# A change to a kernel

A Trainium2 kernel in raw Bass. Each change is traced through the code before it is run; then its result is given, and at the end why.

## The kernel

This version passes the check below. Parts that the changes do not touch are left out, as marked.

~~~python
from collections import namedtuple
from contextlib import ExitStack, contextmanager
import concourse.bass as bass
from concourse import mybir
F32 = mybir.dt.float32
BF16 = mybir.dt.bfloat16
I32 = mybir.dt.int32
ALU = mybir.AluOpType
ACT = mybir.ActivationFunctionType
AX_X = mybir.AxisListType.X
P = 128
D = 128
BATCH, T = 16, 256
N = BATCH * T
NT = N // P
QT = T // P
# ... lines 17 to 20 left out
ROW, ID, WEIGHT, BLANKS = D + 2, D, D + 1, 4
TAKEN = -1e30
EXP_CENTRE = 2e-6
DI, DS, DTR, TAPS = 256, 16, 64, 4
DC = DI // P
# ... lines 26 to 36 left out
    def __init__(self, eng, sem, base=0):
        self.eng, self.sem, self.base, self.n = eng, sem, base, 0
# ... lines 39 to 47 left out
def section(nc, title, *names):
    sems = [nc.alloc_semaphore(f"{title}_{n}") for n in names]
    with ExitStack() as ctx:
        def sb(name, shape, dt=F32):
            return ctx.enter_context(nc.sbuf_tensor(f"{title}_{name}", shape, dt))
        yield namedtuple("Section", names + ("sems", "sb"))(*sems, sems, sb)
    nc.clear_and_free_semaphores(sems)
    nc.all_engine_barrier()
def rows(ap):
    return ap.rearrange("p a b -> p (a b)")
# ... lines 58 to 84 left out
def normalise(nc, g, title, src, dst, dst_t, scale_col=None, bias_col=None, pool_job=None,
              router=None, n_exp=0, disp=None, arriving=(), router_scale=None, prefetch=None, second=None, raw=False,
              table=None, beside=None):
    G = 4
    LB = 7
    RAW_ROOTS = 2
    with section(nc, title, "cols_in", "stats_done", "aggr_done", "var_ready", "std_ready", "rstd_step", "xn_ready",
                 "turned", "t_ready", "job_done", "router_in", "router_scaled", "zeroed", "logits_done", "row_in", "r2_step",
                 "r2_sqrt", "xr_ready", "centre_set", "centred", "w_ready", *ROUTE, *MIX) as s:
        W = s.sb("router", [P, max(n_exp, 1)])
# ... lines 95 to 101 left out
        cols = s.sb("norm_cols", [P, 2])
# ... lines 103 to 114 left out
        with nc.Block() as block:
# ... lines 116 to 246 left out
            def _(act):
# ... lines 248 to 261 left out
                for b in range(NT // G):
# ... lines 263 to 266 left out
                    to = dst_t[:, b * G * P:(b + 1) * G * P]
                    if scale_col is not None:
                        nc.scalar.activation(to, g.ps[:, b % LB, :], ACT.Identity, scale=cols[:, 0:1],
                                             bias=cols[:, 1:2]).then_inc(s.t_ready, 1)
# ... lines 271 to 295 left out
    c.step(v.tensor_scalar(var[:], var[:], -0.5, 1.5, ALU.mult, ALU.add))
    c.step(v.tensor_tensor(r2[:], var[:], inv[:], ALU.mult))
# ... lines 298 to 329 stand in the diff
            return 1 if ch == BESIDE + 1 else 7
        def z_bank(ch):
            return 2 if ch == BESIDE + 1 else 4
        def before(ch):
            return ch - 2 if ch == BESIDE + 2 else ch - 1
        def cols(ch):
            return slice(ch * CH, (ch + 1) * CH)
        with nc.Block() as block:
            @block.sync
            def _(sp):
# ... lines 340 to 342 left out
                for dst, src in ((f.a_neg, "m_a_log"), (f.d_col, "m_d"), (f.w_out, "m_w_out")):
                    sp.dma_start(dst[:], t[src]).then_inc(f.scan_in, 16)
                for i in range(2):
                    sp.dma_start(ybuf[NEAR + i:NEAR + i + 1, :], t["f0_const"][1 - i:2 - i, :]).then_inc(s.near_in, 16)
# ... lines 347 to 357 stand in the diff
                job.gpsimd(pool)
                pool.wait_ge(s.r_placed, 1)
                for i in range(SCATTERED_IN_FRONT):
                    if i < SCATTERED_IN_FRONT - NCH + 1:
# ... lines 362 to 366 left out
            def _(pe):
                def chunk(ch):
                    x = g.xn_t[:, cols(ch)]
                    if ch == 0:
                        pe.wait_ge(s.delta_in, 64)
                    elif ch == BESIDE + 1:
# ... lines 373 to 381 stand in the diff
                    if ch == 0:
                        pe.wait_ge(s.r_done, 1)
                    elif ch != BESIDE + 1:
                        pe.wait_ge(s.zb_done, before(ch) + 1)
# ... lines 386 to 411 left out
                chunk(BESIDE + 1)
                steps(BESIDE)
                steps(BESIDE + 1)
                chunk(BESIDE + 2)
# ... lines 416 to 427 stand in the diff
                def exponent(ch):
                    act.wait_ge(s.abs_done, ch + 1)
                    nc.scalar.activation(e[:, :, cols(ch)], e[:, :, cols(ch)], ACT.Exp,
                                         scale=-1.0).then_inc(s.exp_done, 1)
# ... lines 432 to 435 left out
                act.wait_ge(r.bias_in, 32)
                for b in range(BATCH):
                    p = b % 2
                    if b == AT_SIGMOID:
# ... lines 440 to 447 stand in the diff
                    nc.scalar.activation(rows(gate[:, p]), g.ps[:, 2 * p + 1, :], ACT.Silu).then_inc(s.gate_ready, 1)
                    for c in range(DC):
# ... lines 450 to 470 stand in the diff
                    logarithm(ch - 1)
                    if ch == BESIDE:
                        absolute(BESIDE + 2)
                act.wait_ge(f.scan_in, 48)
                nc.scalar.activation(f.a_neg[:], f.a_neg[:], ACT.Exp).then_inc(s.neg_a, 1)
                logarithm(NCH - 1)
            @block.vector
            def _(dve):
                def take(ch):
# ... lines 480 to 499 stand in the diff
                    nc.vector.scalar_tensor_tensor(out=d, in0=d, scalar=0.0, in1=e[:, :, cols(ch)],
                                                   op0=ALU.max, op1=ALU.add).then_inc(s.delta_done, 1)
                job.vector(dve)
                dve.wait_ge(s.b_out_in, 16)
# ... lines 504 to 518 left out
                give(BESIDE + 2)
                for ch in range(2, NCH - 1):
                    finish(ch)
# ... lines 522 to 541 stand in the diff
    TURN, UP0, UP1, DOWN0, DOWN1 = 0, 2, 4, 6, 7
    A_TURN, A_UP0, A_UP1 = 2, 4, 6
    GRP, SLOTS = 4, 4
# ... lines 545 to 578 stand in the diff
        def due(q):
            if q < Q_GATHER:
                return 0
            return min(2 * NT, -(-(q - Q_GATHER + 1) * 2 * NT // (Q_LAST - 4 - Q_GATHER)))
        def combined_at(q):
            return range(due(q - 3) // (2 * GRP), due(q - 2) // (2 * GRP)) if 0 <= q < NQ else range(0)
        last_groups = range(due(NQ - 3) // (2 * GRP), NGRP)
        with nc.Block() as block:
# ... lines 587 to 595 stand in the diff
                    sp.dma_start(ew[:, e % 2], t["f0_packed"][e]).then_inc(ew_in[e % 2], 16)
                def load_tokens(e):
                    if e >= 2:
                        sp.wait_ge(s.turned, e - 1)
                    sp.dma_start(exin[:, e % 2], disp[e * CAP0:(e + 1) * CAP0, :].rearrange("(t p) d -> p t d", p=P)
                                 ).then_inc(ex_in[e % 2], 16)
                def store_result(e):
# ... lines 603 to 617 stand in the diff
                    e = phase(q, DOWN1 + 2)
                    if e is not None:
# ... lines 620 to 640 stand in the diff
                    if n == 0:
                        pool.wait_ge(s.stored, NE * 16)
                    if n % (2 * GRP) == 0 and j >= SLOTS:
                        for choice in range(2):
                            pool.wait_ge(weighted[choice], j - SLOTS + 1)
# ... lines 646 to 669 stand in the diff
                    for n in range(due(q - 1), due(q)):
# ... lines 671 to 721 stand in the diff
                        if e is None:
# ... lines 723 to 747 left out
                    if e is not None and part == 1:
                        pe.wait_ge(ex_in[e % 2], (e // 2 + 1) * 16)
                        if e >= 1:
                            pe.wait_ge(s.act_done, e * FC)
                        for i in range(CT):
# ... lines 753 to 803 stand in the diff
                        act.wait_ge(s.turned, e + 1)
                        if e >= 1:
                            act.wait_ge(s.h_ready, e * FC)
                        nc.scalar.copy(ext[:], g.ps[:, E0_BANK, :]).then_inc(s.xt_ready, 1)
                    for half, offset in ((0, A_UP0), (1, A_UP1)):
# ... lines 809 to 811 left out
                        for f, at in ((2 * half, E0_BANK), (2 * half + 1, E1_BANK)):
# ... lines 813 to 815 left out
                            nc.scalar.activation(eht[:, f, :], g.ps[:, at, :], ACT.Gelu,
                                                 bias=ew[:, e % 2, B1 + f:B1 + f + 1]).then_inc(s.act_done, 1)
                def weigh(j, k):
# ... lines 819 to 821 left out
                    else:
                        act.wait_ge(s.combined, 2 * (j - 1) + k + 1)
                    for i in range(GRP):
                        ins = nc.scalar.activation(g.ps[:, weighted_bank[k], i * D:(i + 1) * D],
# ... lines 826 to 851 stand in the diff
                for j in combined_at(NQ - 1):
                    weigh(j, 1)
# ... lines 854 to 860 stand in the diff
                v.memset(g.ps[:, DA:DA + RING, :].rearrange("p k (n t) -> p (k n) t", t=T)[:, :, 0:1], 0.0
                         ).then_inc(s.zeroed, 1)
                def unit(i):
# ... lines 864 to 882 stand in the diff
                        dve.wait_ge(s.stored, e * 16)
                    v.tensor_tensor(eyo[:], g.ps[:, E1_BANK, :].rearrange("p (t d) -> p t d", d=D),
                                    ew[:, e % 2, None, B2:B2 + D].to_broadcast([P, CT, D]), ALU.add).then_inc(s.y_out, 1)
                def combine(j, k):
                    dve.wait_ge(weighted[k], j + 1)
# ... lines 888 to 907 stand in the diff
                    for k in range(2):
                        combine(j, k)
# ... lines 910 to 916 stand in the diff
        for k in range(top):
            pool.indirect_dma_start(disp, bass.IndirectOffsetOnAxis(ap=r.scat_i[:, k, i:i + 1], axis=0),
                                    src[:, i, :], None, bounds_check=disp.shape[0] - 1,
                                    oob_is_err=False).then_inc(done, 16)
ROUTE = ("r_in", "r_iota", "r_step", "r_shift", "r_exp", "r_chosen", "r_pos", "r_placed", "r_done")
def routing(nc, g, s, sb, t, title, n_exp, top, cap, first, r, banks=(1, 2), scale=None):
    E, K = n_exp, top
    LB, (POS, TOT) = 7, banks
    biased = title in ("route0", "route1")
    bias = r.bias if title == "route0" else sb("bias", [P, E])
# ... lines 927 to 962 left out
        ch = chosen[:].rearrange("p t e -> p (t e)")
# ... lines 964 to 1133 left out
    def load_tokens(sp, j):
        sp.dma_start(xin[:, j % 2, :], disp[j * P:(j + 1) * P, :]).then_inc(x_in[j % 2], 16)
# ... lines 1136 to 1224 left out
        def gated(j):
            if j >= NJ:
                return
            p = j % 2
            dve.wait_ge(s.a_ready, j + 1)
            if j >= 2:
                dve.wait_ge(s.ht_turned, j - 1)
            nc.vector.tensor_tensor(h[:, p, :], g.ps[:, 4 * p + 2, 0:H1], a[:, p, :], ALU.mult).then_inc(s.h_ready, 1)
# ... lines 1233 to 1259 left out
def layer1(nc, g, t, m_out):
    with ExitStack() as c:
# ... lines 1262 to 1266 left out
        disp = nc.dram_tensor("disp1", (TILES1 * P, D), F32, kind="Internal").ap()
        ybuf = nc.dram_tensor("ybuf1", (TILES1 * P, D), F32, kind="Internal").ap()
# ... lines 1269 to 1271 left out
        r.scattered, r.weights_in = m.scattered, m.weights_in
        w13 = c.enter_context(nc.sbuf_tensor("grouped_w13", [P, E1, 2 * H1], F32))
        w2 = c.enter_context(nc.sbuf_tensor("grouped_w2", [P, E1, len(H1_CUTS) * D], F32))
# ... lines 1275 to 1292 left out
def layer3(nc, g, t, out):
    with ExitStack() as c:
# ... lines 1295 to 1298 left out
        disp = nc.dram_tensor("disp3", (E3 * CAP3, ROW), F32, kind="Internal").ap()
        ybuf = nc.dram_tensor("ybuf3", (N, D), F32, kind="Internal").ap()
        r.r2 = c.enter_context(nc.sbuf_tensor("factor3", [P, NT], F32))
        r.row = None
        gated_and_experts(nc, g, t, out, disp, ybuf, r)
def gated_and_experts(nc, g, t, out, disp, ybuf, r):
    EC = EG // P
# ... lines 1306 to 1310 left out
    FIRST = 31
    HELD = 3
    GRP = 4
    NGRP = NT // GRP
    RESULTS = FIRST + NC + 5
    S_BANK, U_BANK, Z_BANK, V_BANK, O_BANK, TY_BANK, H_BANK = 0, 1, 2, 3, 4, 5, 6
# ... lines 1317 to 1323 left out
        bu = s.sb("bu", [P, EC])
# ... lines 1325 to 1332 left out
        ex_in, ew_in, stored = (s.ex_in0, s.ex_in1, s.ex_in2), (s.ew_in0, s.ew_in1), (s.stored0, s.stored1)
# ... lines 1334 to 1377 left out
                def load_tokens(e):
                    if e >= HELD:
                        for p in range(2):
                            sp.wait_ge(stored[p], landed(p, e - HELD + 1))
                    sp.dma_start(exin[:, e % HELD], disp[e * CAP3:(e + 1) * CAP3, :].rearrange("(t p) d -> p t d", p=P)
                                 ).then_inc(ex_in[e % HELD], 16)
# ... lines 1384 to 1664 left out
                def gated(b):
                    dve.wait_ge(s.o_ready, b + 1)
                    dve.wait_ge(s.u_done, b + 1)
                    if b >= 1:
                        dve.wait_ge(s.f_ready, b)
                    vv.tensor_tensor(rows(gt[:]), g.ps[:, O_BANK, :], rows(ut[:, b % 2]), ALU.mult).then_inc(s.g_ready, 1)
# ... lines 1671 to 1727 left out
    CH = 512
    NCH = N // CH
    EARLY, PB = 2, 4
    y = sb("p_y", [P, 2, 2, CH])
    rem = sb("p_rem", [P, 2, 2, CH])
# ... lines 1733 to 1735 left out
        for ch in range(NCH):
# ... lines 1737 to 1747 left out
        for ch in range(NCH - PB, NCH):
# ... lines 1749 to 1751 left out
        for ch in range(NCH):
# ... lines 1753 to 1781 left out
        for ch in range(NCH):
# ... lines 1783 to 1796 left out
        def high(ch):
            act.wait_ge(s.p_yq, ch + 1)
            act.wait_ge(s.p_yk, ch + 1)
            if ch >= PB:
                act.wait_ge(stored[ch % PB], ch // PB * 32)
            nc.scalar.copy(parts[:, ch % PB, 0:6:5], y[:, ch % 2]).then_inc(s.p_high, 1)
# ... lines 1803 to 1807 left out
        for ch in range(NCH):
# ... lines 1809 to 1816 left out
def attention(nc, g, title, prologue, project, wv, bv, wo, bo, q_parts, k_parts, causal, scale, moe=None, disp=None,
              ybuf=None, r=None, dense=None):
    PAIRS = HEADS // 2
# ... lines 1820 to 1822 left out
    RING = 4
# ... lines 1824 to 1826 left out
    W = 3 * P if causal else 2 * T
# ... lines 1828 to 1833 left out
    GRP = 4
    NGRP = NT // GRP
    NCH = N // 512
# ... lines 1837 to 1913 left out
        pr = s.sb("pr", [P, RING, 2, W])
# ... lines 1915 to 2319 left out
def dense_experts(nc, g, s, sb, t):
# ... lines 2321 to 2324 left out
    H_BANK, A_BANK, Y_BANK, T_BANK, Z_BANK = 0, 4, 5, 6, 7
# ... lines 2326 to 2431 left out
    def scalar(act):
# ... lines 2433 to 2442 left out
        def gelu(e, half):
            if e >= 1 and half == 0:
                act.wait_ge(s.f_y, e)
            for f in (2 * half, 2 * half + 1):
                act.wait_ge(s.f_up, e * FC + f + 1)
                nc.scalar.activation(ht[:, f, :], g.ps[:, H_BANK + f, :], ACT.Gelu,
                                     bias=w[:, e % 2, B1 + f:B1 + f + 1]).then_inc(s.f_act, 1)
# ... lines 2450 to 2508 left out
def layer0(nc, g, t, x_in):
    with ExitStack() as l:
        n = (E0 - FIRST_MLP0) * CAP0
# ... lines 2512 to 2522 stand in the diff
        r.w = l.enter_context(nc.sbuf_tensor("w0", [P, 2, NT], F32))
        r.r2 = l.enter_context(nc.sbuf_tensor("factor0", [P, NT], F32))
        r.row = t["f0_norm"].to_broadcast([P, D])
        r.bias = l.enter_context(nc.sbuf_tensor("router_bias0", [P, E0], F32))
        r.bias_in = m.bias_in
        f = Names()
        f.scan_in = m.scan_in
        f.a_neg = l.enter_context(nc.sbuf_tensor("a_neg", [P, DC, DS], F32))
        f.d_col = l.enter_context(nc.sbuf_tensor("d_col", [P, DC], F32))
        f.w_out = l.enter_context(nc.sbuf_tensor("w_out_m", [P, DC, D], F32))
        with ExitStack() as c:
            f.bc = c.enter_context(nc.sbuf_tensor("b_conv", [P, DC], F32))
            f.w = c.enter_context(nc.sbuf_tensor("w_in_sb", [P, 2 * DI], F32))
            f.wk = c.enter_context(nc.sbuf_tensor("w_taps", [P, TAPS, DI], F32))
            def weights(sp):
                sp.dma_start(r.bias[:], t["f0_router_b"].to_broadcast([P, E0])).then_inc(m.bias_in, 16)
                sp.dma_start(f.bc[:], t["m_b_conv"]).then_inc(m.bias_in, 16)
# ... lines 2540 to 2546 stand in the diff
                pool.wait_ge(m.taps_scaled, 1)
# ... lines 2548 to 2555 stand in the diff
            return ctx.enter_context(nc.sbuf_tensor(name, shape, dt))
        g = Names()
        g.ps = ctx.enter_context(nc.psum_tensor("banks", [P, 8, 512], F32))
# ... lines 2559 to 2561 left out
        g.xn_t = sb("xn_t", [P, N])
        g.ident = sb("ident", [P, P])
        g.ident_b = sb("ident_b", [P, P], BF16)
        g.ones_b = sb("ones_b", [P, P], BF16)
        g.before = sb("before", [P, P], BF16)
# ... lines 2567 to 2579 left out
def layouts(i):
    import numpy as np
    def c(a):
        return np.ascontiguousarray(a)
    def cols(a):
        return c(np.asarray(a).reshape(-1, P).T)
    o = {"x": c(np.asarray(i["L0_attn_inputs"]).reshape(N, D))}
    w_x = np.asarray(i["L0_attn_W_x"])
    o["m_w_in"] = c(i["L0_attn_W_in"])
# ... lines 2589 to 2595 stand in the diff
    o["m_d"] = cols(i["L0_attn_D"])
    o["m_w_out"] = c(np.asarray(i["L0_attn_W_out"]).reshape(DC, P, D).transpose(1, 0, 2))
# ... lines 2598 to 2611 left out
    w1, w2, w3, gate = (np.concatenate([np.asarray(i["L1_ffn_" + k]), np.asarray(i["L1_ffn_new_" + k])])
# ... lines 2613 to 2646 left out
    w_in, b_in = np.asarray(i["L3_attn_W_in"]), np.asarray(i["L3_attn_b_in"])
# ... lines 2648 to 2669 left out
~~~

## The check

Each version is built for the chip and then run in the instruction-level simulator with its race detector on. The run must end, and the outputs must be finite and agree with the reference within bounds. A version can fail by a data race, a semaphore race, a deadlock, NaN or inf, wrong values, a read of memory that it has not written, or a refusal by the build. The simulator fills memory that was never written with NaN and refuses most reads of bytes that still belong to an earlier tile. The race detector takes semaphore waits and drains, with what follows from them, as order. Queue order serves between TensorE's matmuls and transposes, except in the row-tile case below; on another engine it does not order a compute instruction's write after an earlier compute instruction's read, whatever the distance. It also counts as data races, when nothing orders them, two engines on one PSUM bank and 32-partition quadrant, reads included; two matmuls from different row tiles of one tiling mode into one bank and quadrant; and two Pool instructions in which different Q7 cores both read or both write the same 16 partitions, the cores being counted from each operand's start partition. A wait on an engine's compute instruction covers its earlier compute instructions. Most reads of SBUF or PSUM bytes last written under another tensor's name are refused, padding included.

## Change 1, to the kernel above

~~~diff
--- before.py
+++ after.py
@@ -298,32 +298,31 @@
 def second_factor(nc, g, dve, step, root, var, std, inv, r2):
     second_variance(nc, g, dve, step, var)
     second_root(nc, dve, step, root, var, std, inv, r2)
-def mamba_front(nc, g, t, u, gate_d, delta, bc3, r, disp, ybuf, scattered, f):
+def mamba_front(nc, g, t, u, gate_d, delta, bc_d, r, disp, ybuf, scattered, f):
     SHIFTS = ((1, 0), (0, -1), (2, 1), (3, 2))
     AT_COUNT, AT_SIGMOID = 3, 3
     CH = 512
     NCH = N // CH
-    KBC = 3 * 2 * DS
     W = 2 * DS
     FROM, BESIDE = 6, 5
     NEAR = (E0 - FIRST_MLP0) * CAP0
     with section(nc, "front", *ROUTE, "xz_ready", "gate_ready", "gate_out0", "gate_out1", "act_done", "biased",
-                 "b_out_in", "near_in", "delta_in", "dt_ready", "dtx_done", "z_ready", "zb_done", "high_done", "rem_done",
-                 "copied", "split_done", "abs_done", "exp_done", "ln_done", "delta_done", "neg_a") as s:
+                 "b_out_in", "near_in", "delta_in", "dt_ready", "dtx_done", "z_ready", "zb_done", "bc_done",
+                 "bc_out0", "bc_out1", "abs_done", "exp_done", "ln_done", "delta_done", "neg_a") as s:
         gate = s.sb("gate", [P, 2, DC, T])
         b_out = s.sb("b_out", [P, D])
         w_dt_in = s.sb("w_dt_in", [P, P])
-        w_bc = s.sb("w_bc", [P, KBC])
+        w_bc = s.sb("w_bc", [P, W])
         w_dt = s.sb("w_dt", [P, DI])
         b_dt = s.sb("b_dt", [P, DC])
         dtx = s.sb("dtx", [P, 2, CH])
-        rem = s.sb("rem", [KBC, 2, CH])
+        bc = s.sb("bc", [W, 2, CH])
         with ExitStack() as early:
             job = routing(nc, g, s, lambda name, shape, dt=F32: early.enter_context(
                 nc.sbuf_tensor(f"route0_{name}", shape, dt)), t, "route0", E0, 2, CAP0, FIRST_MLP0, r, banks=(4, 5),
                 scale=r.r2[:])
         e = s.sb("e", [P, DC, N])
-        gate_out = (s.gate_out0, s.gate_out1)
+        gate_out, bc_out = (s.gate_out0, s.gate_out1), (s.bc_out0, s.bc_out1)
         def dt_bank(ch):
             return 0 if ch == BESIDE + 1 else 6
         def bc_bank(ch):
@@ -347,11 +346,19 @@
                 sp.dma_start(ybuf[NEAR + 2:NEAR + 2 + N, :].rearrange("(t p) d -> p t d", p=P),
                              g.xn[:]).then_inc(s.near_in, 16)
                 sp.dma_start(ybuf[NEAR + 2 + N:NEAR + 3 + N, :], g.zeros[0:1, 0:D]).then_inc(s.near_in, 16)
+                def store_rows(ch):
+                    sp.wait_ge(s.bc_done, ch + 1)
+                    sp.dma_start(bc_d[0, :, cols(ch)], bc[:, ch % 2]).then_inc(bc_out[ch % 2], 16)
                 for b in range(BATCH):
                     sp.wait_ge(s.gate_ready, b + 1)
                     sp.dma_start(gate_d[:, :, b * T:(b + 1) * T], gate[:, b % 2]).then_inc(gate_out[b % 2], 16)
+                    if 0 <= b - FROM - 1 < BESIDE:
+                        store_rows(b - FROM - 1)
+                for ch in range(BATCH - FROM - 1, NCH):
+                    store_rows(ch)
                 for p in range(2):
                     sp.wait_ge(gate_out[p], BATCH // 2 * 16)
+                    sp.wait_ge(bc_out[p], NCH // 2 * 16)
                 sp.wait_ge(s.near_in, 64)
             @block.gpsimd
             def _(pool):
@@ -373,9 +380,9 @@
                         pe.wait_ge(s.act_done, BATCH)
                     else:
                         pe.wait_ge(s.dtx_done, before(ch) + 1)
-                        pe.wait_ge(s.rem_done, before(ch) + 1)
+                        pe.wait_ge(s.bc_done, before(ch) + 1)
                     nc.tensor.matmul(g.ps[:, dt_bank(ch), :], w_dt_in[:], x, start=True, stop=True)
-                    nc.tensor.matmul(g.ps[0:KBC, bc_bank(ch), :], w_bc[:], x, start=True,
+                    nc.tensor.matmul(g.ps[0:W, bc_bank(ch), :], w_bc[:], x, start=True,
                                      stop=True).then_inc(s.dt_ready, 1)
                 def steps(ch):
                     pe.wait_ge(s.dtx_done, ch + 1)
@@ -416,12 +423,6 @@
                 steps(BESIDE + 2)
             @block.scalar
             def _(act):
-                def high(ch):
-                    act.wait_ge(s.dt_ready, ch + 1)
-                    nc.scalar.copy(bc3[:, cols(ch)], g.ps[0:KBC, bc_bank(ch), :]).then_inc(s.high_done, 1)
-                def lower(ch):
-                    act.wait_ge(s.rem_done, ch + 1)
-                    nc.scalar.copy(bc3[0:2 * W, cols(ch)], rem[0:2 * W, ch % 2]).then_inc(s.copied, 1)
                 def absolute(ch):
                     act.wait_ge(s.zb_done, ch + 1)
                     nc.scalar.activation(e[:, :, cols(ch)], delta[:, :, cols(ch)], ACT.Abs).then_inc(s.abs_done, 1)
@@ -440,8 +441,6 @@
                         job.scalar(act)
                     if 0 <= b - FROM - 1 < BESIDE:
                         absolute(b - FROM - 1)
-                    if 0 <= b - FROM < BESIDE:
-                        high(b - FROM)
                     act.wait_ge(s.xz_ready, b + 1)
                     if b >= 2:
                         act.wait_ge(gate_out[p], b // 2 * 16)
@@ -450,21 +449,13 @@
                         ins = nc.scalar.activation(u[:, c, b * T:(b + 1) * T], g.ps[:, 2 * p, c * T:(c + 1) * T],
                                                    ACT.Silu, bias=f.bc[:, c:c + 1])
                     ins.then_inc(s.act_done, 1)
-                    if 0 <= b - FROM < BESIDE:
-                        lower(b - FROM)
                 nc.scalar.preload_act_table_set("natural_log_exp_and_others")
-                high(BESIDE)
                 exponent(0)
-                lower(BESIDE)
-                high(BESIDE + 1)
                 exponent(1)
-                lower(BESIDE + 1)
                 logarithm(0)
                 absolute(BESIDE)
-                high(BESIDE + 2)
                 exponent(2)
                 logarithm(1)
-                lower(BESIDE + 2)
                 absolute(BESIDE + 1)
                 for ch in range(3, NCH):
                     exponent(ch)
@@ -480,20 +471,15 @@
                     dve.wait_ge(s.dt_ready, ch + 1)
                     if ch >= 2:
                         dve.wait_ge(s.z_ready, ch - 1)
-                        dve.wait_ge(s.split_done, ch - 1)
+                        dve.wait_ge(bc_out[ch % 2], ch // 2 * 16)
                     nc.vector.tensor_copy(dtx[:, ch % 2], g.ps[:, dt_bank(ch), :]).then_inc(s.dtx_done, 1)
-                    dve.wait_ge(s.high_done, ch + 1)
-                    nc.vector.tensor_tensor(rem[:, ch % 2], g.ps[0:KBC, bc_bank(ch), :], bc3[:, cols(ch)],
-                                            ALU.subtract).then_inc(s.rem_done, 1)
+                    nc.vector.tensor_copy(bc[:, ch % 2], g.ps[0:W, bc_bank(ch), :]).then_inc(s.bc_done, 1)
                 def give(ch):
                     dve.wait_ge(s.z_ready, ch + 1)
                     for c in range(DC):
                         ins = nc.vector.tensor_scalar(delta[:, c, cols(ch)], g.ps[:, z_bank(ch) + c, :], b_dt[:, c:c + 1],
                                                       None, ALU.add)
                     ins.then_inc(s.zb_done, 1)
-                    dve.wait_ge(s.copied, ch + 1)
-                    low = bc3[W:2 * W, cols(ch)]
-                    nc.vector.tensor_tensor(low, rem[W:2 * W, ch % 2], low, ALU.subtract).then_inc(s.split_done, 1)
                 def finish(ch):
                     dve.wait_ge(s.ln_done, ch + 1)
                     d = delta[:, :, cols(ch)]
@@ -522,20 +508,15 @@
                 dve.wait_ge(s.neg_a, 1)
                 nc.vector.tensor_scalar(f.a_neg[:], f.a_neg[:], -1.0, None, ALU.mult).then_inc(s.neg_a, 1)
                 finish(NCH - 1)
-def state_selection(nc, pool, sel, filled):
-    nc.gpsimd.memset(sel[:], 0.0).then_inc(filled, 1)
-    pool.wait_ge(filled, 1)
-    for q in range(3):
-        v = sel[2 * DS * q:2 * DS * (q + 1), :]
-        nc.gpsimd.affine_select(out=v, in_=v, compare_op=ALU.not_equal, fill=1.0, base=0,
-                                pattern=[[-1, 2 * DS]], channel_multiplier=1).then_inc(filled, 1)
-        pool.wait_ge(filled, q + 2)
-def mamba_scan(nc, g, t, u, gate_d, delta, bc3, sel, disp, ybuf, r, scattered, f):
-    PAIRS = DS // 2
-    NQ = BATCH * PAIRS
+def mamba_scan(nc, g, t, u, gate_d, delta, bc_d, disp, ybuf, r, scattered, f):
+    TT = 2 * T
+    NB = N // TT
+    NQ = NB * DS
     NU = NQ * DC
-    DA, C_BANK, E0_BANK, BO, Y_BANK, E1_BANK = 0, 3, 4, 5, 6, 7
-    RING = 3
+    DA, E0_BANK, BO, E1_BANK = 0, 4, 5, 7
+    Y_BANK = (3, 6)
+    PIECES = TT // P
+    RING, HELD = 3, 4
     NE, CT = E0 - FIRST_MLP0, CAP0 // P
     W2, B1, B2, WN = FC * P, 2 * FC * P, 2 * FC * P + FC, 2 * FC * P + FC + D
     FIRST, SPACING = NT - SCATTERED_IN_FRONT + 3, 6
@@ -545,34 +526,36 @@
     NGRP = NT // GRP
     Q_GATHER = FIRST + SPACING * (NE - 1) + 11
     Q_LAST = NQ - 3
-    SKIP_BY_ACT = Q_GATHER // PAIRS + 1
     names = [f"gathered{j}" for j in range(NGRP)]
-    with section(nc, "scan", *names, "skip_made", "skip_used", "zeroed", "du_ready", "b_ready", "b_copied", "bu_made",
-                 "da_ready", "scan_done", "c_ready", "hc_ready", "sum_done", "yg_ready", "o_ready", "o_taken",
-                 "gate_in0", "gate_in1", "ew_in0", "ew_in1", "ex_in0", "ex_in1", "turned", "xt_ready", "h_ready",
+    with section(nc, "scan", *names, "skip_made", "zeroed", "du_ready", "bu_made",
+                 "da_ready", "scan_done", "hc_ready", "sum_done", "yg_ready", "o_ready", "o_taken",
+                 "gate_in", "b_in0", "b_in1", "b_in2", "b_in3", "c_in0", "c_in1", "c_in2", "c_in3", "ew_in0", "ew_in1", "ex_in0", "ex_in1", "turned", "xt_ready", "h_ready",
                  "act_done", "y_ready", "y_out", "stored", "weighted0", "weighted1", "combined") as s:
         a_neg, d_col, w_out = f.a_neg, f.d_col, f.w_out
-        skip = s.sb("skip", [P, DC, T])
+        d_diag = s.sb("d_diag", [P, DC, P])
         exp_centre = s.sb("exp_centre", [P, 1])
-        du = s.sb("du", [P, 2, DC, T])
-        hc = s.sb("hc", [P, RING, 2, T])
-        yg = s.sb("yg", [P, DC, T])
-        gate = s.sb("gate", [P, 2, DC, T])
+        du = s.sb("du", [P, 2, DC, TT])
+        b_rows = s.sb("b_rows", [P, HELD, TT])
+        c_rows = s.sb("c_rows", [P, HELD, TT])
+        hc = s.sb("hc", [P, RING, TT])
+        yg = s.sb("yg", [P, DC, TT])
+        gate = s.sb("gate", [P, DC, TT])
         ew = s.sb("ew", [P, 2, WN])
         exin = s.sb("exin", [P, 2, CT, D])
         ext = s.sb("ext", [P, CAP0])
         eht = s.sb("eht", [P, FC, CAP0])
         eyo = s.sb("eyo", [P, CT, D])
-        free = g.xn_t[:].rearrange("p (k n t) -> p k n t", n=2, t=T)
-        bu, b_sb, h = free[:, 0:3], free[:, 3:5], free[:, 5:7]
+        free = g.xn_t[:].rearrange("p (k t) -> p k t", t=TT)
+        bu, h = free[:, 0:HELD], free[:, HELD:HELD + 3]
         gb = g.xn[:].rearrange("p (j k i) d -> p j k i d", j=SLOTS, k=2)
         gathered = s.sems[:NGRP]
         weighted, weighted_bank = (s.weighted0, s.weighted1), (E0_BANK, E1_BANK)
-        gate_in, ew_in, ex_in = (s.gate_in0, s.gate_in1), (s.ew_in0, s.ew_in1), (s.ex_in0, s.ex_in1)
-        def bank(i):
-            return g.ps[:, i, :].rearrange("p (n t) -> p n t", t=T)
-        def row(i):
-            return sel[:, i:i + 1].to_broadcast([3 * 2 * DS, P])
+        ew_in, ex_in = (s.ew_in0, s.ew_in1), (s.ex_in0, s.ex_in1)
+        b_in, c_in = (s.b_in0, s.b_in1, s.b_in2, s.b_in3), (s.c_in0, s.c_in1, s.c_in2, s.c_in3)
+        def span(b):
+            return slice(b * TT, (b + 1) * TT)
+        def inner(ap):
+            return ap.rearrange("p (k t) -> p k t", t=T)[:, :, 1:T]
         def phase(q, offset):
             e, rest = divmod(q - FIRST - offset, SPACING)
             return e if rest == 0 and 0 <= e < NE else None
@@ -587,9 +570,24 @@
             @block.sync
             def _(sp):
                 def load_gate(b):
-                    if b >= 2:
-                        sp.wait_ge(s.yg_ready, b - 1)
-                    sp.dma_start(gate[:, b % 2], gate_d[:, :, b * T:(b + 1) * T]).then_inc(gate_in[b % 2], 16)
+                    if b >= 1:
+                        sp.wait_ge(s.yg_ready, b * DC)
+                    sp.dma_start(gate[:], gate_d[:, :, span(b)]).then_inc(s.gate_in, 16)
+                def load_b(q):
+                    if q >= NQ:
+                        return
+                    b, n = divmod(q, DS)
+                    if q >= HELD:
+                        sp.wait_ge(s.bu_made, (q - HELD + 1) * DC)
+                    sp.dma_start(b_rows[:, q % HELD], bc_d[:, n, span(b)].to_broadcast([P, TT])).then_inc(b_in[q % HELD], 16)
+                def load_c(q):
+                    if q >= NQ:
+                        return
+                    b, n = divmod(q, DS)
+                    if q >= HELD:
+                        sp.wait_ge(s.hc_ready, (q - HELD + 1) * DC)
+                    sp.dma_start(c_rows[:, q % HELD], bc_d[:, DS + n, span(b)].to_broadcast([P, TT])
+                                 ).then_inc(c_in[q % HELD], 16)
                 def load_weights(e):
                     if e >= 2:
                         sp.wait_ge(s.y_ready, e - 1)
@@ -603,15 +601,20 @@
                     sp.wait_ge(s.y_out, e + 1)
                     sp.dma_start(ybuf[e * CAP0:(e + 1) * CAP0, :].rearrange("(t p) d -> p t d", p=P),
                                  eyo[:]).then_inc(s.stored, 16)
+                for q in range(HELD):
+                    load_b(q)
+                    load_c(q)
                 load_gate(0)
-                load_gate(1)
                 load_weights(0)
                 load_weights(1)
-                sp.wait_ge(scattered, 2 * NT * 16)
-                load_tokens(0)
-                load_tokens(1)
                 for q in range(NQ):
-                    b, pr = divmod(q, PAIRS)
+                    b, n = divmod(q, DS)
+                    load_b(q + HELD)
+                    load_c(q + HELD)
+                    if q == FIRST - 2:
+                        sp.wait_ge(scattered, 2 * NT * 16)
+                        load_tokens(0)
+                        load_tokens(1)
                     e = phase(q, TURN + 1)
                     if e is not None and e + 2 < NE:
                         load_tokens(e + 2)
@@ -620,21 +623,14 @@
                         store_result(e)
                         if e + 2 < NE:
                             load_weights(e + 2)
-                    if b >= 1 and pr == 2 and b + 1 < BATCH:
-                        load_gate(b + 1)
+                    if b >= 1 and n == 2:
+                        load_gate(b)
             @block.gpsimd
             def _(pool):
                 nc.gpsimd.memset(exp_centre[:], EXP_CENTRE).then_inc(s.zeroed, 1)
-                def inputs(b):
-                    to = slice(b * T, (b + 1) * T)
-                    nc.gpsimd.tensor_tensor(du[:, b % 2], delta[:, :, to], u[:, :, to], ALU.mult).then_inc(s.du_ready, 1)
-                def skip_term(b):
-                    if b >= 1:
-                        pool.wait_ge(s.skip_used, b)
-                    for c in range(DC):
-                        ins = nc.gpsimd.tensor_scalar(skip[:, c, :], u[:, c, b * T:(b + 1) * T], d_col[:, c:c + 1], None,
-                                                      ALU.mult)
-                    ins.then_inc(s.skip_made, 1)
+                def inputs(b, c):
+                    nc.gpsimd.tensor_tensor(du[:, b % 2, c], delta[:, c, span(b)], u[:, c, span(b)],
+                                            ALU.mult).then_inc(s.du_ready, 1)
                 def fetch(n):
                     i, k = divmod(n, 2)
                     j = i // GRP
@@ -646,24 +642,21 @@
                     pool.indirect_dma_start(gb[:, j % SLOTS, k, i % GRP, :], None, ybuf,
                                             bass.IndirectOffsetOnAxis(ap=r.rows_i[:, k, i:i + 1], axis=0),
                                             bounds_check=ybuf.shape[0] - 1, oob_is_err=False).then_inc(gathered[j], 16)
-                inputs(0)
-                skip_term(0)
+                for c in range(DC):
+                    inputs(0, c)
                 for q in range(NQ):
-                    b, pr = divmod(q, PAIRS)
-                    if pr == 0:
-                        pool.wait_ge(s.du_ready, b + 1)
-                    pool.wait_ge(s.b_copied, q + 1)
+                    b, n = divmod(q, DS)
+                    if n == 0:
+                        pool.wait_ge(s.du_ready, (b + 1) * DC)
+                    pool.wait_ge(b_in[q % HELD], (q // HELD + 1) * 16)
                     for c in range(DC):
                         i = q * DC + c
-                        if i >= RING:
-                            pool.wait_ge(s.scan_done, i - RING + 1)
-                        nc.gpsimd.tensor_tensor(bu[:, i % RING], b_sb[:, q % 2],
-                                                du[:, b % 2, c:c + 1, :].to_broadcast([P, 2, T]),
+                        if i >= HELD:
+                            pool.wait_ge(s.scan_done, i - HELD + 1)
+                        nc.gpsimd.tensor_tensor(bu[:, i % HELD], b_rows[:, q % HELD], du[:, b % 2, c],
                                                 ALU.mult).then_inc(s.bu_made, 1)
-                    if pr == 3 and b + 1 < BATCH:
-                        inputs(b + 1)
-                    if pr == 5 and b + 1 < SKIP_BY_ACT:
-                        skip_term(b + 1)
+                    if n in (5, 9) and b + 1 < NB:
+                        inputs(b + 1, (n - 5) // 4)
                     if q < NT - SCATTERED_IN_FRONT:
                         i = SCATTERED_IN_FRONT + q
                         scatter(nc, pool, scattered, g.xn, disp, r, 2, range(i, i + 1))
@@ -671,51 +664,29 @@
                         fetch(n)
             @block.tensor
             def _(pe):
-                def spread_b(q):
-                    if q >= NQ:
-                        return
-                    b, pr = divmod(q, PAIRS)
-                    if q >= 1:
-                        pe.wait_ge(s.b_copied, q)
-                    if b >= 1 and pr == 4:
-                        pe.wait_ge(s.o_taken, b)
-                    for n in range(2):
-                        ins = nc.tensor.matmul(bank(BO)[:, n, :], row(2 * pr + n), bc3[:, b * T:(b + 1) * T],
-                                               start=True, stop=True)
-                    ins.then_inc(s.b_ready, 1)
-                def spread_c(q):
-                    b, pr = divmod(q, PAIRS)
-                    if q >= 1:
-                        pe.wait_ge(s.hc_ready, 2 * q)
-                    for n in range(2):
-                        ins = nc.tensor.matmul(bank(C_BANK)[:, n, :], row(DS + 2 * pr + n),
-                                               bc3[:, b * T:(b + 1) * T], start=True, stop=True)
-                    ins.then_inc(s.c_ready, 1)
-                def skip_term(b):
+                def skip_term(b, c):
                     if b >= 1:
-                        pe.wait_ge(s.yg_ready, b)
-                    pe.wait_ge(s.skip_made, b + 1)
-                    nc.tensor.matmul(g.ps[:, Y_BANK, :], g.ident[:], rows(skip[:]), start=True,
-                                     stop=False).then_inc(s.skip_used, 1)
+                        pe.wait_ge(s.yg_ready, (b - 1) * DC + c + 1)
+                    if b == 0 and c == 0:
+                        pe.wait_ge(s.skip_made, DC)
+                    nc.tensor.matmul(g.ps[:, Y_BANK[c], :], d_diag[:, c, :], u[:, c, span(b)], start=True, stop=False)
                 def sum_states(i):
                     q, c = divmod(i, DC)
                     pe.wait_ge(s.hc_ready, i + 1)
-                    for n in range(2):
-                        ins = nc.tensor.matmul(bank(Y_BANK)[:, c, :], g.ident[:], hc[:, i % RING, n, :], start=False,
-                                               stop=(i % (PAIRS * DC) == PAIRS * DC - 1 and n == 1))
-                    ins.then_inc(s.sum_done, 1)
-                def project(b, ahead):
-                    pe.wait_ge(s.yg_ready, b + 1)
-                    if ahead < NQ:
-                        pe.wait_ge(s.b_copied, ahead)
-                    else:
-                        pe.wait_ge(s.combined, 2 * NGRP)
-                    for k in range(QT):
-                        out = g.ps[:, BO, k * D:(k + 1) * D]
-                        for c in range(DC):
-                            nc.tensor.matmul(out, yg[:, c, k * P:(k + 1) * P], w_out[:, c, :], start=(c == 0), stop=False)
-                        ins = nc.tensor.matmul(out, g.ident[:], g.x[:, b * QT + k, :], start=False, stop=True)
-                    ins.then_inc(s.o_ready, 1)
+                    nc.tensor.matmul(g.ps[:, Y_BANK[c], :], g.ident[:], hc[:, i % RING], start=False,
+                                     stop=(q % DS == DS - 1)).then_inc(s.sum_done, 1)
+                def project(b, k):
+                    if k == 0:
+                        pe.wait_ge(s.yg_ready, (b + 1) * DC)
+                        if b >= 1:
+                            pe.wait_ge(s.o_taken, b)
+                        if b == NB - 1:
+                            pe.wait_ge(s.combined, 2 * NGRP)
+                    out = g.ps[:, BO, k * D:(k + 1) * D]
+                    for c in range(DC):
+                        nc.tensor.matmul(out, yg[:, c, k * P:(k + 1) * P], w_out[:, c, :], start=(c == 0), stop=False)
+                    nc.tensor.matmul(out, g.ident[:], g.x[:, b * PIECES + k, :], start=False,
+                                     stop=True).then_inc(s.o_ready, 1)
                 def expert(q, part):
                     for half, offset in ((0, DOWN0), (1, DOWN1)):
                         e = phase(q, offset)
@@ -753,51 +724,35 @@
                             ins = nc.tensor.transpose(g.ps[:, E0_BANK, i * P:(i + 1) * P], exin[:, e % 2, i, :],
                                                       g.ident[:])
                         ins.then_inc(s.turned, 1)
-                spread_b(0)
-                spread_b(1)
                 for q in range(NQ):
-                    b, pr = divmod(q, PAIRS)
-                    spread_c(q)
+                    b, n = divmod(q, DS)
+                    if n == 1:
+                        skip_term(b, 1)
                     if q >= 1:
                         sum_states(2 * q - 1)
-                    if b >= 1 and pr == 3:
-                        spread_b(q + 1)
-                    elif not (b >= 1 and pr == 2):
-                        spread_b(q + 2)
                     expert(q, 0)
-                    if pr == 0:
-                        skip_term(b)
+                    if n == 0:
+                        skip_term(b, 0)
                     sum_states(2 * q)
-                    if b >= 1 and pr == 2:
-                        project(b - 1, q + 2)
-                    if b >= 1 and pr == 3:
-                        spread_b(q + 2)
+                    if b >= 1 and 2 <= n < 2 + PIECES:
+                        project(b - 1, n - 2)
                     expert(q, 1)
                 sum_states(NU - 1)
-                project(BATCH - 1, NQ)
+                for k in range(PIECES):
+                    project(NB - 1, k)
             @block.scalar
             def _(act):
                 act.wait_ge(s.zeroed, 2)
                 def decay(i):
                     q, c = divmod(i, DC)
-                    b, pr = divmod(q, PAIRS)
+                    b, n = divmod(q, DS)
                     if i >= RING:
                         act.wait_ge(s.scan_done, i - RING + 1)
-                    for n in range(2):
-                        state = 2 * pr + n
-                        ins = nc.scalar.activation(bank(DA + i % RING)[:, n, 1:T], delta[:, c, b * T + 1:(b + 1) * T],
-                                                   ACT.Exp, scale=a_neg[:, c, state:state + 1], bias=exp_centre[:])
-                    ins.then_inc(s.da_ready, 1)
-                def copy_b(q):
-                    if q >= NQ:
-                        return
-                    act.wait_ge(s.b_ready, q + 1)
-                    if q >= 2:
-                        act.wait_ge(s.bu_made, (q - 1) * DC)
-                    nc.scalar.copy(rows(b_sb[:, q % 2]), g.ps[:, BO, :]).then_inc(s.b_copied, 1)
+                    nc.scalar.activation(inner(g.ps[:, DA + i % RING, :]), inner(delta[:, c, span(b)]), ACT.Exp,
+                                         scale=a_neg[:, c, n:n + 1], bias=exp_centre[:]).then_inc(s.da_ready, 1)
                 def take_out(b):
-                    act.wait_ge(s.o_ready, b + 1)
-                    nc.scalar.copy(rows(g.x[:, b * QT:(b + 1) * QT, :]), g.ps[:, BO, 0:QT * D]).then_inc(s.o_taken, 1)
+                    act.wait_ge(s.o_ready, (b + 1) * PIECES)
+                    nc.scalar.copy(rows(g.x[:, b * PIECES:(b + 1) * PIECES, :]), g.ps[:, BO, :]).then_inc(s.o_taken, 1)
                 def expert(q):
                     e = phase(q, A_TURN)
                     if e is not None:
@@ -826,26 +781,20 @@
                                                    gb[:, j % SLOTS, k, i, :], ACT.Copy,
                                                    scale=r.w[:, k, j * GRP + i:j * GRP + i + 1])
                     ins.then_inc(weighted[k], 1)
-                def skip_term(b):
-                    act.wait_ge(s.skip_used, b)
-                    for c in range(DC):
-                        ins = nc.scalar.activation(skip[:, c, :], u[:, c, b * T:(b + 1) * T], ACT.Copy,
-                                                   scale=d_col[:, c:c + 1])
-                    ins.then_inc(s.skip_made, 1)
-                copy_b(0)
+                def skip_scale(c):
+                    nc.scalar.activation(d_diag[:, c, :], g.ident[:], ACT.Copy,
+                                         scale=d_col[:, c:c + 1]).then_inc(s.skip_made, 1)
                 for q in range(NQ):
-                    b, pr = divmod(q, PAIRS)
+                    b, n = divmod(q, DS)
                     decay(2 * q)
-                    if pr == 5 and SKIP_BY_ACT <= b + 1 < BATCH:
-                        skip_term(b + 1)
-                    if not (b >= 1 and pr == 3):
-                        copy_b(q + 1)
+                    if q == 0:
+                        for c in range(DC):
+                            skip_scale(c)
                     for j in combined_at(q - 1):
                         weigh(j, 1)
                     decay(2 * q + 1)
-                    if b >= 1 and pr == 3:
+                    if b >= 1 and n == 2 + PIECES:
                         take_out(b - 1)
-                        copy_b(q + 1)
                     expert(q)
                     for j in combined_at(q):
                         weigh(j, 0)
@@ -854,7 +803,7 @@
                 for j in last_groups:
                     for k in range(2):
                         weigh(j, k)
-                take_out(BATCH - 1)
+                take_out(NB - 1)
             @block.vector
             def _(dve):
                 v = nc.vector
@@ -864,19 +813,21 @@
                     q, c = divmod(i, DC)
                     dve.wait_ge(s.da_ready, i + 1)
                     dve.wait_ge(s.bu_made, i + 1)
-                    v.tensor_tensor_scan(rows(h[:, i % 2]), g.ps[:, DA + i % RING, :], rows(bu[:, i % RING]), 0.0,
+                    v.tensor_tensor_scan(h[:, i % 3], g.ps[:, DA + i % RING, :], bu[:, i % HELD], 0.0,
                                          ALU.mult, ALU.add).then_inc(s.scan_done, 1)
                     dve.wait_ge(s.scan_done, i + 1)
-                    dve.wait_ge(s.c_ready, q + 1)
+                    if c == 0:
+                        dve.wait_ge(c_in[q % HELD], (q // HELD + 1) * 16)
                     if i >= RING:
                         dve.wait_ge(s.sum_done, i - RING + 1)
-                    v.tensor_tensor(hc[:, i % RING], h[:, i % 2], bank(C_BANK), ALU.mult).then_inc(s.hc_ready, 1)
-                def gated(b):
-                    dve.wait_ge(s.sum_done, (b + 1) * PAIRS * DC)
-                    dve.wait_ge(gate_in[b % 2], (b // 2 + 1) * 16)
-                    if b >= 1:
-                        dve.wait_ge(s.o_ready, b)
-                    v.tensor_tensor(yg[:], bank(Y_BANK), gate[:, b % 2], ALU.mult).then_inc(s.yg_ready, 1)
+                    v.tensor_tensor(hc[:, i % RING], h[:, i % 3], c_rows[:, q % HELD], ALU.mult).then_inc(s.hc_ready, 1)
+                def gated(b, c):
+                    dve.wait_ge(s.sum_done, ((b + 1) * DS - 1) * DC + c + 1)
+                    if c == 0:
+                        dve.wait_ge(s.gate_in, (b + 1) * 16)
+                        if b >= 1:
+                            dve.wait_ge(s.o_ready, b * PIECES)
+                    v.tensor_tensor(yg[:, c], g.ps[:, Y_BANK[c], :], gate[:, c], ALU.mult).then_inc(s.yg_ready, 1)
                 def take_result(e):
                     dve.wait_ge(s.y_ready, e + 1)
                     if e >= 1:
@@ -888,20 +839,22 @@
                     n = 2 * j + k
                     if n:
                         dve.wait_ge(s.combined, n)
-                    dve.wait_ge(s.o_taken, min((j + 1) * GRP // QT, BATCH - 1))
+                    dve.wait_ge(s.o_taken, min((j + 1) * GRP // PIECES, NB - 1))
                     xs = rows(g.x[:, j * GRP:(j + 1) * GRP, :])
                     v.tensor_tensor(xs, g.ps[:, weighted_bank[k], :], xs, ALU.add).then_inc(s.combined, 1)
                 for q in range(NQ):
-                    b, pr = divmod(q, PAIRS)
+                    b, n = divmod(q, DS)
                     unit(2 * q)
-                    if b >= 1 and pr == 0:
-                        gated(b - 1)
+                    if b >= 1 and n == 0:
+                        gated(b - 1, 0)
                     e = phase(q, DOWN1 + 1)
                     if e is not None:
                         take_result(e)
                     for j in combined_at(q - 1):
                         combine(j, 0)
                     unit(2 * q + 1)
+                    if b >= 1 and n == 0:
+                        gated(b - 1, 1)
                     for j in combined_at(q - 1):
                         combine(j, 1)
                 for j in combined_at(NQ - 1):
@@ -910,7 +863,8 @@
                 for j in last_groups:
                     for k in range(2):
                         combine(j, k)
-                gated(BATCH - 1)
+                for c in range(DC):
+                    gated(NB - 1, c)
 SCATTERED_IN_FRONT = 28
 def scatter(nc, pool, done, src, disp, r, top, tiles=range(NT)):
     for i in tiles:
@@ -2512,11 +2466,10 @@
         disp = nc.dram_tensor("disp0", (n, D), F32, kind="Internal").ap()
         ybuf = nc.dram_tensor("ybuf0", (n + 2 + N + 1, D), F32, kind="Internal").ap()
         gate_d = nc.dram_tensor("gate0", (P, DC, N), F32, kind="Internal").ap()
-        m = l.enter_context(section(nc, "moe0", "sel_set", "scattered", "taps_in", "taps_scaled", "scan_in", "bias_in"))
+        bc_d = nc.dram_tensor("states0", (1, 2 * DS, N), F32, kind="Internal").ap()
+        m = l.enter_context(section(nc, "moe0", "scattered", "taps_in", "taps_scaled", "scan_in", "bias_in"))
         u = l.enter_context(nc.sbuf_tensor("u", [P, DC, N], F32))
         delta = l.enter_context(nc.sbuf_tensor("delta", [P, DC, N], F32))
-        bc3 = l.enter_context(nc.sbuf_tensor("bc3", [3 * 2 * DS, N], BF16))
-        sel = l.enter_context(nc.sbuf_tensor("state_sel", [3 * 2 * DS, 2 * DS], BF16))
         r = Names()
         r.rows_i = l.enter_context(nc.sbuf_tensor("rows0", [P, 2, NT], I32))
         r.scat_i = l.enter_context(nc.sbuf_tensor("places0", [P, 2, NT], I32))
@@ -2540,7 +2493,6 @@
                 sp.dma_start(f.w[:], t["m_w_in"]).then_inc(m.taps_in, 16)
                 sp.dma_start(f.wk[:], t["m_taps"].to_broadcast([P, TAPS, DI])).then_inc(m.taps_in, 16)
             def pool_job(pool, done):
-                state_selection(nc, pool, sel, m.sel_set)
                 pool.wait_ge(m.taps_in, 32)
                 nc.gpsimd.tensor_tensor(f.wk[:], f.w[:, None, 0:DI].to_broadcast([P, TAPS, DI]), f.wk[:],
                                         ALU.mult).then_inc(m.taps_scaled, 1)
@@ -2548,8 +2500,8 @@
             normalise(nc, g, "norm0", g.x, g.xn, g.xn_t, arriving=x_in, router=t["f0_router"], n_exp=E0,
                       router_scale=t["f0_norm_col"], disp=disp, prefetch=weights, pool_job=pool_job,
                       second=r)
-            mamba_front(nc, g, t, u, gate_d, delta, bc3, r, disp, ybuf, m.scattered, f)
-        mamba_scan(nc, g, t, u, gate_d, delta, bc3, sel, disp, ybuf, r, m.scattered, f)
+            mamba_front(nc, g, t, u, gate_d, delta, bc_d, r, disp, ybuf, m.scattered, f)
+        mamba_scan(nc, g, t, u, gate_d, delta, bc_d, disp, ybuf, r, m.scattered, f)
 def program(nc, t, out):
     with ExitStack() as ctx:
         def sb(name, shape, dt=F32):
@@ -2589,7 +2541,7 @@
     o["m_taps"] = c(np.asarray(i["L0_attn_K_conv"])[:, 0, :][None])
     o["m_b_conv"] = cols(i["L0_attn_b_conv"])
     o["m_w_dt_in"] = c(np.pad(w_x[:, :DTR], ((0, 0), (0, P - DTR))))
-    o["m_w_bc"] = c(np.concatenate([w_x[:, DTR:]] * 3, axis=1))
+    o["m_w_bc"] = c(w_x[:, DTR:])
     o["m_w_dt"] = c(np.pad(np.asarray(i["L0_attn_W_dt"]), ((0, P - DTR), (0, 0))))
     o["m_b_dt"] = cols(i["L0_attn_b_dt"])
     o["m_a_log"] = c(np.asarray(i["L0_attn_A_log"]).reshape(DC, P, DS).transpose(1, 0, 2))
~~~

### Trace

1. The hunks in order.
 - `mamba_front` signature and allocations: `bc3` becomes DRAM `bc_d`; `rem` becomes `bc` [32, 2, 512]; `w_bc` shrinks to [P, 32]; semaphores `bc_done`, `bc_out0/1` replace the high/rem/copied/split set.
 - Front sync: new `store_rows(ch)` writes `bc_d` from `bc`; a loop, a tail loop and a final wait on `bc_out`.
 - Front PE: chunk waits `bc_done`; matmul output is `g.ps[0:32, bc_bank]`.
 - Front ACT: `high` and `lower` removed. Front DVE: `take` copies `bc`; `give` loses its split.
 - `mamba_scan`: `state_selection` removed; blocks of 512 tokens; banks Y (3, 6), BO 5; new `b_rows`, `c_rows`, `d_diag`; HELD = 4.
 - Scan SP, Pool, PE, ACT and DVE loops rewritten over `b, n = divmod(q, DS)`.
 - `layer0` and `layouts`: `bc_d` of (1, 32, 4096); `bc3`, `sel` and `sel_set` dropped; `m_w_bc` no longer tripled.

2. Constants. N = 16*256 = 4096. In the front CH = 512, so NCH = 8; FROM = 6, BESIDE = 5, BATCH = 16. In the scan TT = 512, NB = 8, NQ = 128, NU = 256, PIECES = 4.

3. Operands of the front. `bc[:, ch % 2]` is [32, 512] and `g.ps[0:W, bc_bank(ch), :]` is [32, 512], a VectorE copy from PSUM to SBUF. `w_bc` [128, 32] as the stationary operand gives 32 output partitions. `bc_d[0, :, cols(ch)]` is [32, 512]. Shapes agree, and the DMA touches only SBUF and DRAM.

4. Is `bc` overwritten while a store reads it? `take(ch)` for ch >= 2 has `dve.wait_ge(bc_out[ch % 2], ch // 2 * 16)`. ch = 2 needs bc_out[0] >= 16 (store 0); ch = 4 needs 32 (stores 0, 2); ch = 6 needs 48 (0, 2, 4); ch = 7 needs bc_out[1] >= 48 (1, 3, 5). The buffer is guarded, and two stores on one semaphore are never in flight together, since store ch+2 waits `bc_done` behind that wait. This closes as a race question, but it requires store 5 to be issued before `take(7)` can proceed.

5. Are all eight stores issued? The printed loop is `for b in range(BATCH)` with `if 0 <= b - FROM - 1 < BESIDE: store_rows(b - FROM - 1)`.
 - b = 0..6: b - 7 is negative, so nothing.
 - b = 7, 8, 9, 10, 11: `store_rows(0)` to `store_rows(4)`.
 - b = 12..15: b - 7 = 5..8, and 5 < 5 is false, so nothing.
 - The tail is `for ch in range(BATCH - FROM - 1, NCH)`, which is `range(9, 8)` and is empty.
 So chunks 5, 6 and 7 are never stored. The tail's start does not match the loop's last chunk.

6. What waits on the missing stores? After the loop SP runs `sp.wait_ge(bc_out[p], NCH // 2 * 16)`, that is 64 for each p. The increments are 16 per `store_rows`: bc_out[0] receives stores 0, 2, 4 = 48; bc_out[1] receives stores 1, 3 = 32. The only printed `then_inc` on these semaphores is the one in `store_rows`. The semaphores are new in this change, so no left-out line of the old kernel names them. SP stops at 48 < 64 for ever.
 VectorE also stops: `take(7)` needs bc_out[1] >= 48 and only 32 can arrive. The calls of `take` are in left-out lines, but the SP wait alone is enough.

7. Does a hang start earlier, at `store_rows(0)`? After storing gate 7, SP waits bc_done >= 1. ACT at b = 9 needs gate_out[1] >= 64, which is gate stores 1, 3, 5, 7, already issued. In the old code ACT waited `dt_ready` 1 in `high(0)` at b = 6, so chunk 0 was due by then. The `take(0)` call is left out; nothing printed shows an earlier stop.

8. Build refusal by space? Per partition in the scan: `d_diag` 1024 B against `skip` 2048; `du` 8192 against 4096; `b_rows` and `c_rows` 8192 each, new; `hc` 6144 as before; `yg` 4096 against 2048; `gate` 4096 as before. `bc3` frees 8192 and `sel` 64. The net is roughly +13 KiB. Large tensors: `u` and `delta` 32 KiB each, x, xn and xn_t 16 KiB each, scan new set about 37 KiB, expert buffers about 25 KiB: about 174 KiB plus small ones. The Trainium skill's page SBUF — State Buffer gives about 208 KiB usable. No refusal shows, although left-out tensors prevent an exact sum.

9. Scan, for completeness. `h[:, i % 3]` is rewritten by scan i after the multiply i-3 read it; the wait `scan_done >= i` in `unit(i-1)` covers earlier VectorE instructions, so that closes. `bu` has 4 slots and Pool waits scan_done i-3, so scan i-4 is finished. `b_rows` reloads wait bu_made (q-3)*2 and `c_rows` reloads hc_ready (q-3)*2; both close.
 `du` is rewritten at n = 5 and 9, long after the previous block's products were covered by the `scan_done` waits.
 `skip_term(b, 1)` at n = 1 precedes `sum_states(2q-1)`, the first c = 1 unit of that block, so the `start=True` is ahead of its group, and it waits on `yg_ready` (b-1)*2+2.

10. A second possible cycle: `combine(6, 0)` now waits o_taken 7, which comes from `take_out(6)` at q = 118, behind `project(6, 3)` at PE q = 117. Whether VectorE reaches that combine too early depends on NE, whose constants are left out; with NE = 12 the combine falls at q = 118 and proceeds. This stays undecided and lies behind the front in any case.

11. Would unwritten `bc_d` columns be read? Columns 2560 to 4095 of `states0` would be unwritten, but the front section ends with block completion and a barrier, and SP never completes that block. The scan is not reached, so the hang is met before any such read.

12. Weighing. The certain fault is the unissued `store_rows(5..7)`: SP needs 64 on both semaphores and can get only 48 and 32, on every schedule. The space and race suspicions close or do not show. The forecast is a deadlock in the front section.

Verdict before the run: it deadlocks (chance of passing: 2 in 100).

### Result

The version deadlocked.

~~~text
DeadlockException: Deadlock detected!
simulate(): machine quiescent with 24 timeline(s) still parked — deadlock:
  core 0 I-1116: parked on SemWait { wait: SyncWait { sync_type: semaphore, id: 130, ant_name: Some("front_zb_done"), wait_mode: sem_ge_imm, wait_value: Some(8), wait_reg: None }, receive_overhead_ns: 8 }
  core 0 I-1287: parked on SemWait { wait: SyncWait { sync_type: semaphore, id: 133, ant_name: Some("front_bc_out1"), wait_mode: sem_ge_imm, wait_value: Some(48), wait_reg: None }, receive_overhead_ns: 7 }
[cut]
~~~

## Trying a fix

Steps 5 and 6 found it. In the cut message `front_bc_out1` 48 is `take(7)`'s wait, which lacks store 5; `front_zb_done` 8 is `absolute(7)`, parked behind it. The tail must issue chunks 5, 6 and 7, so it must start at `BESIDE`, where the loop stops.

~~~diff
--- before.py
+++ after.py
@@ -355,5 +355,5 @@
                     if 0 <= b - FROM - 1 < BESIDE:
                         store_rows(b - FROM - 1)
-                for ch in range(BATCH - FROM - 1, NCH):
+                for ch in range(BESIDE, NCH):
                     store_rows(ch)
                 for p in range(2):
~~~

Stores 0 to 7 now run once each, so both `bc_out` semaphores reach 64. Store 5 needs only `bc_done` 6, which precedes `take(7)`, so no cycle arises. The scan now runs for the first time. Its main risk is `combine(6, 0)` waiting for `o_taken` 7 ahead of `take_out(6)`, which depends on the unprinted NE; with the likely 12 it proceeds. Left-out lines keep some doubt. Chance of passing: 86 in 100.

The patched version passed the check.

The run confirms that the new tail ends the deadlock and that nothing behind it fails in the simulator; the patched version was not run on a chip. The patch cures the fault and gives up no part of the change. One correction: "Store 5 needs only `bc_done` 6" overlooks SP's queue, where `gate_ready` 16 comes first. That `absolute(7)` is parked behind `take(7)` follows through `steps(7)` and `give(7)`, where the increment of `z_ready` is in left-out lines.

## Why change 1 failed

The deciding rule, that a wait whose increments are never issued cannot end, comes from the code and the message. Before the change `bc3` stayed in SBUF, so no store could be missed. The new tail also writes the remaining columns of `bc_d`. A chip would hang as well (not run): the Trainium skill's Debugging Trainium Hangs page lists unsatisfiable semaphore waits as a cause of hangs.

The trace in hindsight. The forecast of a deadlock was right and for the right cause. Steps 5 and 6 decided it.

Step 8 is false in "scan new set about 37 KiB": the listed buffers `d_diag`, `exp_centre`, `du`, `b_rows`, `c_rows`, `hc`, `yg` and `gate` sum to 39,940 bytes, about 39 KiB, so its total of about 174 KiB is about 176 KiB.

Step 10 stayed open because `NE` is not printed. The patched version keeps that wait and ends, so its doubt and the step 9 reuses are settled for the simulator only; the space doubt is settled by the build.

To carry over. When a store is spread over a loop with a guard and finished by a tail loop, list the chunks each part issues and compare their total of increments with every wait on that semaphore; here, with the guard kept, the tail had to start at its bound `BESIDE`.
